# A change to a kernel

A Trainium2 kernel in raw Bass. Each change is traced through the code before it is run; then its result is given, and at the end why.

## The inputs

From the reference program:

~~~python
kernel_name = 'mk_vit_tower_postln_d4_tok_img256_r4_822c09'
~~~

The reference program's inputs, by name, type and shape:

~~~text
x: float32 [16, 3, 96, 96]
L0_tok_W: float32 [64, 768]
L0_tok_b: float32 [64]
L0_attn_ln_w: float32 [64]
L0_attn_ln_b: float32 [64]
L0_attn_Wu: float32 [64, 128]
L0_attn_bu: float32 [128]
L0_attn_Wv: float32 [64, 128]
L0_attn_bv: float32 [128]
L0_attn_Wbase: float32 [64, 128]
L0_attn_bbase: float32 [128]
L0_attn_q_w: float32 [1, 128]
L0_attn_q_b: float32 [1, 128]
L0_attn_k_w: float32 [1, 128]
L0_attn_k_b: float32 [1, 128]
L0_attn_w_rel: float32 [2047]
L0_attn_Wo: float32 [128, 64]
L0_attn_bo: float32 [64]
L0_ffn_gate_w: float32 [64, 8]
L0_ffn_gate_b: float32 [8]
L0_ffn_w1: float32 [8, 64, 256]
L0_ffn_b1: float32 [8, 256]
L0_ffn_w2: float32 [8, 256, 64]
L0_ffn_b2: float32 [8, 64]
L1_attn_nu_log: float32 [64]
L1_attn_theta_log: float32 [64]
L1_attn_gamma_log: float32 [64]
L1_attn_B_re: float32 [64, 64]
L1_attn_B_im: float32 [64, 64]
L1_attn_C_re: float32 [64, 64]
L1_attn_C_im: float32 [64, 64]
L1_ffn_router_w: float32 [8, 64]
L1_ffn_w1: float32 [8, 64, 64]
L1_ffn_b1: float32 [8, 64]
L1_ffn_w2: float32 [8, 64, 64]
L1_ffn_b2: float32 [8, 64]
L2_attn_Wq: float32 [64, 64]
L2_attn_Wk: float32 [64, 64]
L2_attn_Wv: float32 [64, 64]
L2_attn_Wo: float32 [64, 64]
L2_ffn_gamma: float32 [64]
L2_ffn_beta: float32 [64]
L2_ffn_Wr: float32 [64, 8]
L2_ffn_br: float32 [8]
L2_ffn_W1: float32 [8, 64, 128]
L2_ffn_b1: float32 [8, 128]
L2_ffn_W2: float32 [8, 128, 64]
L2_ffn_b2: float32 [8, 64]
L3_attn_W: float32 [64, 64]
L3_ffn_W1: float32 [64, 256]
L3_ffn_b1: float32 [256]
L3_ffn_Wg: float32 [256, 8]
L3_ffn_bg: float32 [8]
L3_ffn_Wd: float32 [8, 256, 64]
L3_ffn_bd: float32 [8, 64]
~~~

## The kernel

This version passes the check below. Parts that the changes do not touch are left out, as marked.

~~~python
from contextlib import ExitStack
import numpy as np
import concourse.bass as bass
from concourse import mybir
ALU = mybir.AluOpType
ACT = mybir.ActivationFunctionType
AX = mybir.AxisListType.X
F32 = mybir.dt.float32
BF16 = mybir.dt.bfloat16
I32 = mybir.dt.int32
P = 128
IMAGES, SIDE, PATCH, CHANNELS = 16, 96, 16, 3
POS = (SIDE // PATCH) ** 2
TOK = IMAGES * POS
D = 64
HALF = TOK // 2
TT, NT = 96, HALF // 96
PER = IMAGES // 2
IN_K = CHANNELS * PATCH * PATCH // P
E = 8
CAP = -(-5 * TOK // (4 * E))
MPE = 1024
HEADS, DH, TOP = 4, 16, 8
SPAD = 40
QT = 5
FT = 5
NEG = -1.0e30
EPS = 1e-5
FMAX = 3.4028234e38
PI = float(np.pi)
WIDTHS = [
# ... lines 32 to 45 left out
OFF = {}
# ... lines 47 to 50 left out
WCOLS = _at
GROUPS = {"tok": ("tok_w", "gamma_log"), "a0": ("bu", "bo_row"), "f0": ("gate_w", "w1_0"), "f0b": ("w2_0", "w2_0"),
          "cen": ("lru_c1", "b2_2"), "r1": ("lru_b1", "w1_1"), "r2": ("wq2", "w1_2"), "r3": ("W3", "Wd")}
CONST_WIDTHS = [("ident", P), ("ident2", P), ("centre", P), ("mean", 2), ("rope_c", POS), ("rope_s", POS), ("sign", 1),
                ("first", E)]
COFF = {}
_at = 0
for _name, _w in CONST_WIDTHS:
    COFF[_name] = (_at, _at + _w)
    _at += _w
CCOLS = _at
BCONST_WIDTHS = [("ones_tri", 2 * TT), ("ident", P), ("id2", D), ("selk", QT * P)]
BOFF = {}
_at = 0
for _name, _w in BCONST_WIDTHS:
    BOFF[_name] = (_at, _at + _w)
    _at += _w
BCOLS = _at
SEL1, SEL2 = 2 * E * P, E * P
SEMS = """tok_w const bconst sels maskk patch0 patch1 patch2 patch3 patch4 patch5
w_a0 w_f0 w_f0b w_cen w_r1 w_r2 w_r3
rows_c wo_c cen_c rows_zero still topped replaced filled idrep
acc sq xc var ve rs bc hp xn
dve_step act_step pool_step
lru_exp lru_ang lru_sin lru_tab
proj_base proj_base_sw proj_v proj_u silu_base silu_v silu_u rope_in q_ready k_ready qk_done kern_ready ctx_done uc_ready
logits exp_in exp_out onehot counted comb_split comb_turned comb_t ctf_ready gates z_done act_out gated y_done
guard_read guarded
lru_u lru_w
k_done q_done v2_done q_hi q_parts k_parts k_bounce k_bcast v2_ready score_mm score_red exp2_in exp2_out
prob2 prob2_t prob2_copied ctx2_done ctx2_ready
x3_done x3_ready s3_done h3_t h3_copied exp3_in exp3_out p3_ready p3_t p3_copied
h3_ready y3_done comb3_done g3_turned g3_ready hres
ln_stat ln_aggr stored""".split()
def tower(nc, patches, weights, consts, bconsts, sels, maskk, scratch, out):
    with ExitStack() as ctx:
        def sb(name, shape, dt=F32):
            return ctx.enter_context(nc.sbuf_tensor(name, shape, dt))
        S = {n: ctx.enter_context(nc.semaphore(n)) for n in SEMS}
        X = sb("patch_sb", [P, IN_K, TOK])
        WT = sb("weights_sb", [P, WCOLS])
        CT = sb("consts_sb", [P, CCOLS])
        BT = sb("bconsts_sb", [P, BCOLS], BF16)
        SL = sb("selectors", [P, SEL1 + SEL2], BF16)
        def w(name, rows=P, r0=0):
            a, b = OFF[name]
            return WT[r0:r0 + rows, a:b]
        def c(name, rows=P, r0=0):
            a, b = COFF[name]
            return CT[r0:r0 + rows, a:b]
        def cb(name, rows=P, r0=0):
            a, b = BOFF[name]
            return BT[r0:r0 + rows, a:b]
        HP = sb("h", [P, HALF])
        XN = sb("xn", [P, HALF])
        XC = sb("centred", [P, HALF])
        SQ = sb("squares", [P, HALF])
        VE = sb("var_eps", [TT, 4 * NT])
        RS = sb("rstd", [TT, 4 * NT])
# ... lines 110 to 113 left out
        V = sb("v_sb", [P, 8, P])
        QP, QS, KP, KS = (sb(n, [P, TOK]) for n in ("qp", "qs", "kp", "ks"))
        QF, KF = sb("q_rot", [P, TOK]), sb("k_rot", [P, TOK])
        ST, KT = sb("s_biased", [P, 8, POS]), sb("kernel_T", [P, 8, POS])
        UC = sb("u_ctx", [P, TOK])
# ... lines 119 to 126 left out
        CTF = sb("combine_parts_T32", [P, HALF])
        idle_in = sb("idle_operand", [P, 512], BF16)
        RING, GRING = 8, 4
        HR = sb("hidden", [P, RING, 2, HALF])
        HG = sb("hidden_gated", [P, GRING, 2, HALF])
        RY = sb("guard_y", [P, HALF])
# ... lines 133 to 138 left out
        Cin, Sin, Cout, Sout = (sb(n, [P, POS]) for n in ("rot_in_c", "rot_in_s", "rot_out_c", "rot_out_s"))
        rr = sb("decay", [P, TOK])
        ua, ub = sb("lru_ua", [P, TOK]), sb("lru_ub", [P, TOK])
        wst = sb("lru_state", [P, TOK])
        WC, WS = sb("lru_wc", [P, TOK]), sb("lru_ws", [P, TOK])
        QA = sb("q_parts12", [P, QT * P], BF16)
        QB = sb("q_part3_sel", [P, QT * P], BF16)
        q2b = sb("q2_tmp", [D, QT * P], BF16)
        qres = sb("q_rest", [P, QT * P])
        KB = sb("k_parts_img", [P, POS * D], BF16)
        k1f = sb("k_rest", [TT, NT * P])
        kp3 = sb("k_parts_tok", [TT, 3, NT * P], BF16)
        SC = sb("scores", [P, QT, HEADS, SPAD])
        REP = sb("scores_rest", [P, QT, HEADS, SPAD])
        PR = sb("probs", [P, QT, HEADS, 64])
        top = sb("top8", [P, QT, HEADS, 8])
        d20 = [sb(f"row_stat{i}", [P, QT * HEADS]) for i in range(2)]
        PT = sb("probs_T", [P, 2, QT * P])
        VB = sb("v_blockdiag", [P, 2, IMAGES, 2 * DH])
        CX = sb("ctx2_sb", [P, HALF])
        XT = sb("x3_T", [P, HALF])
        E3 = sb("exp3_sb", [P, 8, POS])
        S3 = sb("s3_sb", [P, 8, POS])
        r3 = [sb(f"row3_{i}", [P, 8]) for i in range(3)]
        ET = sb("probs3_T", [POS, 8, P])
        HB = sb("h_by_image", [POS, PER, P])
        HH = HR[:, 0:2, :, :].rearrange("p c h n -> p c (h n)")
        G3 = sb("gates3_T", [E, FT, P])
        YM = X[:, :, :].rearrange("p k t -> p (k t)")[:, 0:FT * E * D].rearrange("p (i e d) -> p i e d", e=E, d=D)
        YR = sb("y3_sum", [P, FT, D])
        R = sb("residual", [P, FT, D])
        stat = sb("ln_stat_sb", [P, FT, 6])
        mv = sb("ln_mean_var", [P, FT, 2])
        O = sb("out_sb", [P, FT, D])
        warm = sb("table_warm", [1, 1])
        PS = ctx.enter_context(nc.psum_tensor("ps", [P, 8, 512], F32))
        ZA, ZB, G, YB, MB = 0, 2, 4, 6, 7
        def two(bank, rows=P, r0=0):
            return PS[r0:r0 + rows, bank:bank + 2, 0:HALF]
        def flat2(bank, n, rows=P):
            return PS[0:rows, bank:bank + 2, :].rearrange("p b f -> p (b f)")[:, 0:n]
        def halves(ap):
            return ap.rearrange("p (h n) -> p h n", h=2)
        psY = PS[:, YB, 0:HALF]
        psVar = PS[0:TT, G, 0:2 * NT]
        psBC = PS[:, G + 1, 0:HALF]
        psBC2 = PS[:, G, 0:HALF]
        psL = PS[0:TT, MB, 0:2 * NT * E].rearrange("p (i e) -> p i e", e=E)
        psN = PS[0:TT, MB, 64:64 + 2 * NT * E].rearrange("p (i e) -> p i e", e=E)
        psCT = PS[0:6 * E, MB, 128:128 + HALF // 2].bitcast(BF16)
        def cols(t):
            return slice(t * TT, (t + 1) * TT)
        def rows(h):
            return slice(h * 64, h * 64 + 64)
        def img(b):
            return (b % 2) * 64, b // 2
        FFN = {0: (2 * E, lambda ch: ch // 2), 1: (E // 2, lambda ch: ch), 2: (E, lambda ch: ch)}
        BASE = {0: 0, 1: 2 * E, 2: 2 * E + E // 2}
        GBASE = {0: 0, 1: E, 2: E + E // 2}
        CHUNKS = 2 * E + E // 2 + E
        block = ctx.enter_context(nc.Block())
        @block.sync
        def _(sp):
            def load(group, sem):
                a, b = OFF[GROUPS[group][0]][0], OFF[GROUPS[group][1]][1]
                sp.dma_start(WT[:, a:b], weights[:, a:b]).then_inc(S[sem], 16)
            load("tok", "tok_w")
            for k in range(IN_K):
                sp.dma_start(X[:, k, :], patches[k]).then_inc(S[f"patch{k}"], 16)
            sp.dma_start(CT[:, :], consts).then_inc(S["const"], 16)
            load("a0", "w_a0")
            load("f0", "w_f0")
            sp.dma_start(BT[:, :], bconsts).then_inc(S["bconst"], 16)
            sp.wait_ge(S["rows_zero"], 3)
            sp.dma_start(SL[0:6 * E, :], sels).then_inc(S["sels"], 16)
            load("f0b", "w_f0b")
# ... lines 215 to 227 left out
            for i in range(4):
                at = (i // 2) * HALF + (i % 2) * P
                sp.dma_start(out[at:at + P, :], O[:, i, :]).then_inc(S["stored"], 16)
            for h in range(2):
                sp.dma_start(out[h * HALF + 2 * P:(h + 1) * HALF, :], O[32 * h:32 * h + 32, 4, :]).then_inc(S["stored"], 16)
            sp.wait_ge(S["stored"], 6 * 16)
        @block.gpsimd
        def _(pool):
            steps = [0]
            def link(ins):
                steps[0] += 1
                ins.then_inc(S["pool_step"], 1)
                pool.wait_ge(S["pool_step"], steps[0])
            def rstd(k):
                pool.wait_ge(S["ve"], k + 1)
                n = 4 * NT if k == 5 else 2 * NT
                pool.tensor_tensor(RS[:, 0:n], VE[:, 0:n], mhalf[0:TT, 0:n], ALU.pow).then_inc(S["rs"], 1)
            def gates32(n):
                pool.wait_ge(S["comb_t"], n + 1)
                pool.tensor_copy(CTF[0:6 * E, :], CT3[0:6 * E, :]).then_inc(S["ctf_ready"], 1)
# ... lines 248 to 251 left out
            for n, (t, value) in enumerate(fills):
                pool.memset(t, value).then_inc(S["filled"], 1)
            pool.wait_ge(S["filled"], len(fills))
            pool.wait_ge(S["lru_exp"], 2)
            link(pool.tensor_scalar(par[:, 4:5], par[:, 2:3], 1.0 / (2 * PI), None, ALU.mult))
# ... lines 257 to 268 left out
            pool.tensor_copy(KB[0:64, :].rearrange("p (s e) -> p s e", s=POS),
                             cb("id2", 64).unsqueeze(1).to_broadcast([64, POS, D])).then_inc(S["idrep"], 1)
            pool.wait_ge(S["idrep"], 1)
            pool.tensor_copy(QB[64:120, :], cb("selk", 56, 64)).then_inc(S["idrep"], 1)
            pool.wait_ge(S["idrep"], 2)
            rstd(1)
            gates32(0)
# ... lines 276 to 278 left out
            link(pool.tensor_scalar(tt1[:, 0:1], par[:, 6:7], par[:, 6:7], -2.0, ALU.mult, ALU.mult))
            link(pool.tensor_scalar(ck[:, 1:2], tt1[:, 0:1], 1.0, None, ALU.add))
            known = 1
            while known < POS - 1:
                n = min(known, POS - 1 - known)
                cz, sz = ck[:, known:known + 1], sk[:, known:known + 1]
                cj, sj = ck[:, 1:n + 1], sk[:, 1:n + 1]
                new = slice(known + 1, known + n + 1)
                link(pool.tensor_scalar(tt1[:, 0:n], sj, sz, None, ALU.mult))
                link(pool.tensor_scalar(tt2[:, 0:n], sj, cz, None, ALU.mult))
                link(pool.tensor_scalar(ck[:, new], cj, cz, None, ALU.mult))
                link(pool.tensor_scalar(sk[:, new], cj, sz, None, ALU.mult))
                link(pool.tensor_tensor(ck[:, new], ck[:, new], tt1[:, 0:n], ALU.subtract))
                link(pool.tensor_tensor(sk[:, new], sk[:, new], tt2[:, 0:n], ALU.add))
                known += n
            pool.tensor_scalar(Cin[:, :], ck[:, :], par[:, 3:4], None, ALU.mult).then_inc(S["lru_tab"], 1)
            pool.tensor_scalar(Sin[:, :], sk[:, :], par[:, 3:4], c("sign"), ALU.mult, ALU.mult).then_inc(S["lru_tab"], 1)
            pool.tensor_scalar(Cout[:, :], ck[:, :], c("sign"), None, ALU.mult).then_inc(S["lru_tab"], 1)
            pool.tensor_scalar(Sout[:, :], sk[:, :], -1.0, None, ALU.mult).then_inc(S["lru_tab"], 1)
            rstd(2)
            rstd(3)
            gates32(1)
            rstd(4)
            rstd(5)
            gates32(2)
            rstd(6)
            rstd(7)
            pool.wait_ge(S["ve"], 9)
            pool.tensor_tensor(m6[5][:, 0:FT], m6[4][:, 0:FT], mhalf[:, 0:FT], ALU.pow).then_inc(S["rs"], 1)
        @block.tensor
        def _(pe):
            mm = pe.matmul
            def idle(n, bank):
                for _ in range(n):
                    mm(PS[:, bank, :], idle_in[:, 0:P], idle_in[:, :], start=True, stop=True)
            def variance(k):
                idle(1, ZA)
                pe.wait_ge(S["sq"], k + 1)
                for t in range(NT):
                    last = mm(psVar[:, 2 * t:2 * t + 2], SQ[:, cols(t)], c("mean"), start=True, stop=True)
                last.then_inc(S["var"], 1)
            def broadcast(dst, at):
                for t in range(NT):
                    for h in range(2):
                        last = mm(dst[rows(h), cols(t)], RS[:, at + 2 * t + h:at + 2 * t + h + 1].to_broadcast([TT, D]),
                                  c("ident", TT)[:, 0:TT], start=True, stop=True)
                last.then_inc(S["bc"], 1)
            def spread(k):
                idle(4, ZA)
                pe.wait_ge(S["rs"], k + 1)
                broadcast(psBC, 0)
                idle(2, ZA)
            def residual(name, stop=False):
                mm(psY, c(name), HP[:, :], start=True, stop=stop, skip_group_check=True)
            def logits(n, src, weight):
                for t in range(NT):
                    last = mm(PS[0:TT, MB, 2 * E * t:2 * E * (t + 1)], src[:, cols(t)], w(weight), start=True, stop=True)
                last.then_inc(S["logits"], 1)
            def ffn(n, src):
# ... lines 338 to 341 left out
                def up(ch):
                    z = ZA if ch % 2 == 0 else ZB
                    if ch >= 2:
                        pe.wait_ge(S["act_out"], BASE[n] + ch - 1)
                    for h in range(2):
                        last = mm(PS[:, z + h, 0:HALF], w1[rows(h), ch, :], src[rows(h), :], start=True, stop=True)
                    last.then_inc(S["z_done"], 1)
                def gate(g, before):
                    for h in range(2):
                        if before > 0:
                            pe.wait_ge(S["gated"], 2 * (BASE[n] + before - 1) + h + 1)
                        mm(PS[:, G + h, 0:HALF], sel[:, g, h, :], CT3[:, :], start=True, stop=True)\
                            .then_inc(S["gates"], 1)
                def down(ch):
                    pe.wait_ge(S["gated"], 2 * (BASE[n] + ch) + 2)
                    for h in range(2):
                        last = mm(PS[rows(h), YB, 0:HALF], w2[:, ch, :], HG[:, ch % GRING, h, :],
                                  start=False, stop=(ch == chunks - 1), skip_group_check=True)
                    last.then_inc(S["y_done"], 1)
# ... lines 361 to 395 left out
                down(chunks - 1)
            pe.wait_ge(S["still"], 1)
            pe.wait_ge(S["rows_c"], 2)
            pe.wait_ge(S["filled"], 1)
            mm(psY, w("tok_b_row", 1), ones[0:1, :], start=True, stop=False, skip_group_check=True)
            tokw = w("tok_w").rearrange("p (k d) -> p k d", k=IN_K)
# ... lines 402 to 447 left out
            pe.wait_ge(S["silu_u"], 1)
            pe.wait_ge(S["wo_c"], 1)
            pe.wait_ge(S["hp"], 1)
            residual("ident")
# ... lines 452 to 473 left out
            for bank, name in ((ZA, "lru_b1"), (ZB, "lru_b2")):
                for h in range(2):
                    last = mm(PS[:, bank + h, 0:HALF], w(name)[rows(h), :], HP[rows(h), :], start=True, stop=True)
                last.then_inc(S["lru_u"], 1)
            pe.wait_ge(S["cen_c"], 1)
            residual("ident")
            idle(9, MB)
# ... lines 481 to 496 left out
            for t in range(NT):
                last = mm(PS[0:TT, ZA, t * P:(t + 1) * P], HP[:, cols(t)], w("wk"), start=True, stop=True)
            last.then_inc(S["k_done"], 1)
            for h in range(2):
                last = mm(PS[:, ZB + h, 0:HALF], w("wq2")[rows(h), :],
                          HP[rows(h), :].rearrange("p (b n) -> p n b", n=POS), start=True, stop=True)
            last.then_inc(S["q_done"], 1)
            for b8 in range(PER):
                for hp in range(2):
                    for h in range(2):
                        last = mm(PS[hp * 64:hp * 64 + POS, G + h, b8 * 32:(b8 + 1) * 32],
                                  HP[rows(h), b8 * POS:(b8 + 1) * POS],
                                  w("wv2")[rows(h), hp * 32:(hp + 1) * 32], start=True, stop=True)
            last.then_inc(S["v2_done"], 1)
            residual("ident")
            idle(8, MB)
            pe.wait_ge(S["q_parts"], 3)
            idle(4, MB)
            pe.wait_ge(S["idrep"], 2)
            pe.wait_ge(S["maskk"], 16)
            pe.wait_ge(S["k_bcast"], 16)
            n = 0
            for j in range(QT):
                for g in range(j + 1):
                    keys = min(8, POS - 8 * g)
                    if n >= 4:
                        pe.wait_ge(S["score_red"], n - 3)
                    k2 = 120 if g == j else 112
                    mm(PS[:, n % 4, 0:keys * D].rearrange("p (s e) -> p s e", e=D), QA[:, j * P:(j + 1) * P],
                       cb("id2").unsqueeze(1).to_broadcast([P, keys, D]), start=True, stop=False)
                    mm(PS[:, n % 4, 0:keys * D], QB[0:k2, j * P:(j + 1) * P],
                       KB[0:k2, g * 8 * D:(g * 8 + keys) * D], start=False, stop=True).then_inc(S["score_mm"], 1)
                    n += 1
            pe.wait_ge(S["score_red"], n)
            idle(7, MB)
            pe.wait_ge(S["topped"], QT * HEADS)
            idle(7, MB)
            pe.wait_ge(S["replaced"], QT * HEADS)
            idle(7, MB)
            pe.wait_ge(S["exp2_in"], 1)
            idle(4, MB)
            pe.wait_ge(S["exp2_out"], 1)
            idle(7, MB)
            pe.wait_ge(S["prob2"], 1)
            for pair in range(2):
                z = flat2(ZA if pair == 0 else ZB, QT * P)
                for j in range(QT):
                    last = pe.transpose(z[:, j * P:(j + 1) * P],
                                        PR[:, j, 2 * pair:2 * pair + 2, :].rearrange("p h s -> p (h s)"), c("ident"))
                last.then_inc(S["prob2_t"], 1)
            pe.wait_ge(S["prob2_copied"], 2)
            pe.wait_ge(S["v2_ready"], 4)
            for b8 in range(PER):
                for pair in range(2):
                    for h in range(2):
                        src = PT[:, pair, :].rearrange("p (j h n b) -> p h b j n", j=QT, h=2, b=8)
                        last = mm(PS[h * 64 + pair * 32:h * 64 + pair * 32 + 32, MB, b8 * SPAD:(b8 + 1) * SPAD]
                                  .rearrange("p (j n) -> p j n", j=QT),
                                  VB[:, pair, h * PER + b8, :], src[:, h, b8], start=True, stop=True)
            last.then_inc(S["ctx2_done"], 1)
            idle(2, ZA)
            pe.wait_ge(S["ctx2_ready"], 1)
            mm(psY, w("wo2"), CX[:, :], start=False, stop=True, skip_group_check=True).then_inc(S["acc"], 1)
            variance(5)
            pe.wait_ge(S["rs"], 6)
            broadcast(psBC2, 2 * NT)
            spread(5)
            pe.wait_ge(S["xn"], 2)
# ... lines 565 to 570 left out
            pe.wait_ge(S["hp"], 7)
            mm(PS[:, ZB, 0:HALF], w("W3"), HP[:, :], start=True, stop=True).then_inc(S["x3_done"], 1)
            for b8 in range(PER):
                last = pe.transpose(PS[0:POS, G + b8 // 4, (b8 % 4) * P:(b8 % 4 + 1) * P],
                                    HP[:, b8 * POS:(b8 + 1) * POS], c("ident"))
            last.then_inc(S["h3_t"], 1)
            residual("ident")
# ... lines 578 to 609 left out
            def tok3(i, ch):
                return HH[:, ch, i * P:min(TOK, (i + 1) * P)]
            def n3(i):
                return P if i < 4 else 64
# ... lines 614 to 644 left out
        def _(act):
            steps = [0]
            def link(ins):
                steps[0] += 1
                ins.then_inc(S["act_step"], 1)
                act.wait_ge(S["act_step"], steps[0])
            def square(k, sem, count):
                act.wait_ge(S[sem], count)
                act.activation(SQ[:, :], psY, ACT.Square).then_inc(S["sq"], 1)
            def table(func):
                act.activation(warm[:, :], warm[:, :], func)
            def hidden(n, func, chunk):
                for ch in chunk:
                    at = BASE[n] + ch
                    act.wait_ge(S["z_done"], at + 1)
                    if at >= RING:
                        act.wait_ge(S["gated"], 2 * (at - RING) + 2)
                    act.activation(HR[:, at % RING, :, :], two(ZA if ch % 2 == 0 else ZB), func,
                                   bias=w(f"b1_{n}")[:, ch:ch + 1]).then_inc(S["act_out"], 1)
            act.wait_ge(S["tok_w"], 16)
            link(act.activation(par[:, 0:1], w("nu"), ACT.Exp))
            link(act.activation(par[:, 1:2], par[:, 0:1], ACT.Exp, scale=-1.0))
            act.activation(par[:, 2:3], w("theta"), ACT.Exp).then_inc(S["lru_exp"], 1)
            act.activation(par[:, 3:4], w("gamma_log"), ACT.Exp).then_inc(S["lru_exp"], 1)
            act.wait_ge(S["lru_ang"], 1)
            act.activation(par[:, 5:6], par[:, 4:5], ACT.Sin).then_inc(S["lru_sin"], 1)
            act.activation(par[:, 6:7], par[:, 4:5], ACT.Sin, scale=0.5).then_inc(S["lru_sin"], 1)
            act.wait_ge(S["filled"], 6)
            table(ACT.Silu)
            square(0, "acc", 1)
            act.wait_ge(S["w_a0"], 16)
            act.wait_ge(S["proj_base"], 1)
            act.activation(halves(B1[:, :]), two(ZA), ACT.Silu, bias=w("bbase")).then_inc(S["silu_base"], 1)
            act.wait_ge(S["proj_base_sw"], 1)
            act.activation(halves(B2[:, :]), two(G), ACT.Silu, bias=w("bbase_sw")).then_inc(S["silu_base"], 1)
# ... lines 680 to 683 left out
            act.wait_ge(S["proj_v"], 1)
            act.activation(V[:, :, :].rearrange("p q e -> p (q e)"), flat2(ZB, 8 * P), ACT.Silu)\
               .then_inc(S["silu_v"], 1)
            act.wait_ge(S["proj_u"], 1)
            act.activation(halves(U[:, :]), two(YB), ACT.Silu, bias=w("bu")).then_inc(S["silu_u"], 1)
            table(ACT.Exp)
            square(1, "acc", 2)
            act.wait_ge(S["exp_in"], 1)
            act.activation(ex[0:TT, :, :], t8[0][0:TT, :, :], ACT.Exp).then_inc(S["exp_out"], 1)
            act.wait_ge(S["w_f0"], 16)
            hidden(0, ACT.Relu, range(2 * E))
            table(ACT.Gelu)
            square(2, "acc", 3)
            square(3, "acc", 4)
            act.wait_ge(S["w_r1"], 16)
            hidden(1, ACT.Gelu, range(1))
            act.wait_ge(S["exp_in"], 2)
            act.activation(m6[2][0:TT, :], m6[1][0:TT, :], ACT.Tanh, scale=0.5).then_inc(S["exp_out"], 1)
            hidden(1, ACT.Gelu, range(1, E // 2))
            table(ACT.Exp)
            square(4, "y_done", BASE[2])
            act.wait_ge(S["v2_done"], 1)
            for hp in range(2):
                for h in range(2):
                    act.activation(VB[hp * 64:hp * 64 + POS, :, h * PER:(h + 1) * PER, hp * DH:(hp + 1) * DH],
                                   PS[hp * 64:hp * 64 + POS, G + h, 0:256].rearrange("p (b a d) -> p a b d", a=2, d=DH),
                                   ACT.Copy).then_inc(S["v2_ready"], 1)
            act.wait_ge(S["exp2_in"], 1)
            act.activation(SC[:, :, :, :], SC[:, :, :, :], ACT.Exp).then_inc(S["exp2_out"], 1)
            table(ACT.Gelu)
            act.wait_ge(S["prob2_t"], 2)
            act.activation(PT[:, 1, :], flat2(ZB, QT * P), ACT.Copy).then_inc(S["prob2_copied"], 1)
            act.wait_ge(S["ctx2_done"], 1)
            act.activation(CX[:, :].rearrange("p (b n) -> p b n", n=POS),
                           PS[:, MB, 0:PER * SPAD].rearrange("p (b n) -> p b n", n=SPAD)[:, :, 0:POS],
                           ACT.Copy).then_inc(S["ctx2_ready"], 1)
            square(5, "acc", 5)
            act.wait_ge(S["w_r2"], 16)
            hidden(2, ACT.Gelu, range(1))
            act.wait_ge(S["exp_in"], 3)
            act.activation(m6[2][0:TT, :], m6[1][0:TT, :], ACT.Tanh, scale=0.5).then_inc(S["exp_out"], 1)
            hidden(2, ACT.Gelu, range(1, E))
            table(ACT.Exp)
            square(6, "y_done", CHUNKS)
            act.wait_ge(S["x3_done"], 1)
            act.activation(XT[:, :], PS[:, ZB, 0:HALF], ACT.Copy).then_inc(S["x3_ready"], 1)
            act.wait_ge(S["h3_t"], 1)
            act.activation(HB[:, :, :].rearrange("p b d -> p (b d)"), flat2(G, PER * P, POS), ACT.Copy)\
               .then_inc(S["h3_copied"], 1)
            act.wait_ge(S["exp3_in"], 1)
            act.activation(E3[:, :, :], S3[:, :, :], ACT.Exp, scale=float(D) ** -0.5).then_inc(S["exp3_out"], 1)
            table(ACT.Gelu)
            act.wait_ge(S["p3_t"], 1)
            act.activation(ET[:, :, :].rearrange("p q t -> p (q t)"), flat2(ZB, 8 * P, POS), ACT.Copy)\
               .then_inc(S["p3_copied"], 1)
            square(7, "acc", 6)
# ... lines 740 to 746 left out
            act.wait_ge(S["exp_in"], 4)
            act.activation(ex[:, 0:FT, :], t8[0][:, 0:FT, :], ACT.Exp).then_inc(S["exp_out"], 1)
            act.wait_ge(S["g3_turned"], 1)
            act.activation(G3[:, 0:4, :].rearrange("p i t -> p (i t)"), PS[0:E, MB, 0:512], ACT.Copy)\
               .then_inc(S["g3_ready"], 1)
            act.wait_ge(S["g3_turned"], 2)
            act.activation(G3[:, 4, 0:64], PS[0:E, MB, 0:64], ACT.Copy).then_inc(S["g3_ready"], 1)
        @block.vector
        def _(dve):
            steps = [0]
            def step(ins):
                steps[0] += 1
                ins.then_inc(S["dve_step"], 1)
            def sync():
                dve.wait_ge(S["dve_step"], steps[0])
            def link(ins):
                step(ins)
                sync()
            def centre_rows(a, parts, groups, sem):
                x = WT[0:parts, a:a + groups * D].rearrange("p (g d) -> p g d", d=D)
                link(dve.tensor_reduce(csum[0:parts, 0:groups], x, AX, ALU.add))
                sums = csum[0:parts, 0:groups].unsqueeze(2).to_broadcast([parts, groups, D])
                dve.scalar_tensor_tensor(x, sums, -1.0 / D, x, ALU.mult, ALU.add).then_inc(S[sem], 1)
            def variance(k):
                dve.wait_ge(S["sq"], k + 1)
                dve.tensor_copy(XC[:, :], psY).then_inc(S["xc"], 1)
                dve.wait_ge(S["var"], k + 1)
                if k == 5:
                    step(dve.tensor_scalar(VE[:, 2 * NT:4 * NT], psVar, 1.0 + EPS, EPS * EPS, ALU.mult, ALU.add))
                    sync()
                dve.tensor_scalar(VE[:, 0:2 * NT], psVar, EPS, None, ALU.add).then_inc(S["ve"], 1)
            def normalise(k, dst, sem):
                dve.wait_ge(S["bc"], k + 1 if k < 5 else k + 2)
                dve.tensor_tensor(dst, XC[:, :], psBC, ALU.mult).then_inc(S[sem], 1)
            def col(x, p, n):
                return x[0:p, 0:n].unsqueeze(2).to_broadcast([p, n, E])
            def t_(x, p, n):
                return x[0:p, 0:n, :]
            def top_first(dst, score, best, tmp, mxi, p, n):
                link(dve.tensor_tensor(t_(tmp, p, n), t_(score, p, n), col(best, p, n), ALU.is_equal))
                link(dve.tensor_tensor(t_(tmp, p, n), t_(tmp, p, n),
                                       c("first", p).unsqueeze(1).to_broadcast([p, n, E]), ALU.mult))
                link(dve.tensor_reduce(mxi[0:p, 0:n], t_(tmp, p, n), AX, ALU.max))
                link(dve.tensor_tensor(t_(dst, p, n), t_(tmp, p, n), col(mxi, p, n), ALU.is_equal))
            def split_gates(n):
                link(dve.tensor_copy(comb3[:, :, 0:E], comb[0:TT, :, :]))
                link(dve.tensor_tensor(t8[1][0:TT, :, :], comb[0:TT, :, :], comb3[:, :, 0:E], ALU.subtract))
                link(dve.tensor_copy(comb3[:, :, E:2 * E], t8[1][0:TT, :, :]))
                dve.tensor_tensor(comb3[:, :, 2 * E:3 * E], t8[1][0:TT, :, :], comb3[:, :, E:2 * E],
                                  ALU.subtract).then_inc(S["comb_split"], 1)
                dve.wait_ge(S["comb_turned"], n + 1)
                dve.tensor_copy(CT3[0:6 * E, :], psCT).then_inc(S["comb_t"], 1)
            def top2(n):
# ... lines 800 to 803 left out
                link(dve.tensor_reduce(m6[4][0:p, :], lg[0:p, :, :], AX, ALU.max))
                dve.tensor_tensor(m6[1][0:p, :], m6[4][0:p, :], m6[0][0:p, :], ALU.subtract).then_inc(S["exp_in"], 1)
                top_first(t8[3], lg, m6[4], t8[1], m6[3], p, k)
                dve.wait_ge(S["exp_out"], n + 1)
# ... lines 808 to 813 left out
            def gate_hidden(n):
                chunks, gate_of = FFN[n]
                for ch in range(chunks):
                    at = BASE[n] + ch
                    dve.wait_ge(S["act_out"], at + 1)
                    if at >= GRING:
                        dve.wait_ge(S["y_done"], at - GRING + 1)
                    for h in range(2):
                        dve.wait_ge(S["gates"], 2 * (GBASE[n] + gate_of(ch)) + h + 1)
                        dve.tensor_tensor(HG[:, at % GRING, h, :], HR[:, at % RING, h, :], PS[:, G + h, 0:HALF], ALU.mult)\
                           .then_inc(S["gated"], 1)
            dve.memset(idle_in[:, :], 0.0).then_inc(S["still"], 1)
            dve.memset(SL[:, :], 0.0).then_inc(S["rows_zero"], 1)
            dve.memset(CT3[:, :], 0.0).then_inc(S["rows_zero"], 1)
            dve.memset(CTF[:, :], 0.0).then_inc(S["rows_zero"], 1)
            dve.wait_ge(S["tok_w"], 16)
            centre_rows(OFF["tok_w"][0], P, IN_K, "rows_c")
            dve.wait_ge(S["rows_c"], 1)
            centre_rows(OFF["tok_b_row"][0], 1, 2, "rows_c")
            variance(0)
# ... lines 834 to 836 left out
            dve.wait_ge(S["hp"], 1)
            dve.tensor_scalar(XN[:, :], QF[:, 0:HALF], w("ln_w"), w("ln_b"), ALU.mult, ALU.add).then_inc(S["xn"], 1)
            dve.wait_ge(S["w_a0"], 16)
            centre_rows(OFF["Wo"][0], P, 1, "dve_step")
# ... lines 841 to 845 left out
            def imgs(x):
                return x[:, :].rearrange("p (b n) -> p b n", b=IMAGES)
            def parity(x):
                return x[:, :].rearrange("p (q a n) -> p a q n", a=2, n=POS)
# ... lines 850 to 852 left out
            link(dve.tensor_tensor(imgs(QS), imgs(QS), tab_s, ALU.mult))
            dve.tensor_tensor(QF[:, :], QP[:, :], QS[:, :], ALU.add).then_inc(S["q_ready"], 1)
            dve.wait_ge(S["rope_in"], 3)
            step(dve.tensor_tensor(imgs(KP), imgs(KP), tab_c, ALU.mult))
            dve.wait_ge(S["rope_in"], 4)
            link(dve.tensor_tensor(imgs(KS), imgs(KS), tab_s, ALU.mult))
            dve.tensor_tensor(KF[:, :], KP[:, :], KS[:, :], ALU.add).then_inc(S["k_ready"], 1)
            dve.wait_ge(S["qk_done"], 1)
            s8 = PS[:, ZA, 0:8 * POS].rearrange("p (q m) -> p q m", q=8)
# ... lines 862 to 871 left out
            def router(n, scaled):
                p, k = TT, 2 * NT
                dve.wait_ge(S["logits"], n + 1)
                if scaled is not None:
                    dve.wait_ge(S["rs"], scaled + 1)
                    link(dve.tensor_tensor(lg[0:p, :, :], psL, col(RS, p, k), ALU.mult))
                if n == 0:
                    link(dve.tensor_tensor(lg[0:p, :, :], lg[0:p, :, :],
                                           w("gb0", p).unsqueeze(1).to_broadcast([p, k, E]), ALU.add))
                if n == 2:
                    link(dve.tensor_tensor(lg[0:p, :, :], psL,
                                           w("br", p).unsqueeze(1).to_broadcast([p, k, E]), ALU.add))
# ... lines 884 to 912 left out
            def by_image(ap):
                return ap[:, :].rearrange("p (h b n) -> p h b n", h=2, b=8)
            def over_images(tab):
                return tab[:, :].unsqueeze(1).unsqueeze(1).to_broadcast([P, 2, 8, POS])
# ... lines 917 to 931 left out
            dve.wait_ge(S["k_done"], 1)
            psK = PS[0:TT, ZA, 0:NT * P].rearrange("p (t h e) -> p h t e", t=NT, h=2)
            def by_half(x):
                return x.rearrange("p (h t e) -> p h t e", h=2, t=NT)
            dve.tensor_copy(by_half(kp3[:, 0, :]), psK).then_inc(S["k_parts"], 1)
            dve.wait_ge(S["k_parts"], 1)
            link(dve.tensor_tensor(by_half(k1f[:, :]), psK, by_half(kp3[:, 0, :]), ALU.subtract))
            dve.tensor_copy(kp3[:, 1, :], k1f[:, :]).then_inc(S["k_parts"], 1)
            dve.wait_ge(S["k_parts"], 2)
            dve.tensor_tensor(kp3[:, 2, :], k1f[:, :], kp3[:, 1, :], ALU.subtract).then_inc(S["k_parts"], 1)
            def slots(x, r0=0, n=P):
                return x[r0:r0 + n, :].rearrange("p (j h r) -> p h j r", j=QT, h=2)
            dve.wait_ge(S["q_done"], 1)
            psQ = PS[:, ZB:ZB + 2, 0:320].rearrange("p h (j r) -> p h j r", j=QT)
            dve.tensor_copy(slots(QA), psQ).then_inc(S["q_hi"], 1)
            dve.wait_ge(S["q_hi"], 1)
            link(dve.tensor_tensor(slots(qres), psQ, slots(QA), ALU.subtract))
            dve.tensor_copy(QA[64:128, :], qres[64:128, :]).then_inc(S["q_parts"], 1)
            dve.wait_ge(S["q_parts"], 1)
            dve.tensor_copy(q2b[:, :], qres[0:64, :]).then_inc(S["q_parts"], 1)
            dve.wait_ge(S["q_parts"], 2)
            dve.tensor_tensor(QB[0:64, :], qres[0:64, :], q2b[:, :], ALU.subtract).then_inc(S["q_parts"], 1)
            n = 0
            for j in range(QT):
                for g in range(j + 1):
                    keys = min(8, POS - 8 * g)
                    dve.wait_ge(S["score_mm"], n + 1)
                    dve.tensor_reduce(SC[:, j, :, 8 * g:8 * g + keys].rearrange("p h s -> p s h"),
                                      PS[:, n % 4, 0:keys * D].rearrange("p (s h d) -> p s h d", h=HEADS, d=DH),
                                      AX, ALU.max).then_inc(S["score_red"], 1)
                    n += 1
            dve.wait_ge(S["score_red"], n)
            for j in range(QT):
                for h in range(HEADS):
                    dve.max(top[:, j, h, :], SC[:, j, h, :]).then_inc(S["topped"], 1)
            dve.wait_ge(S["topped"], QT * HEADS)
            for j in range(QT):
                for h in range(HEADS):
                    dve.match_replace(REP[:, j, h, :], top[:, j, h, :], SC[:, j, h, :], 3 * NEG)\
                        .then_inc(S["replaced"], 1)
            dve.wait_ge(S["replaced"], QT * HEADS)
            sc20 = SC[:, :, :, :].rearrange("p j h s -> p (j h) s")
            rep20 = REP[:, :, :, :].rearrange("p j h s -> p (j h) s")
            pr20 = PR[:, :, :, 0:SPAD].rearrange("p j h s -> p (j h) s")
            def row20(x):
                return x.unsqueeze(2).to_broadcast([P, QT * HEADS, SPAD])
            link(dve.tensor_tensor(rep20, sc20, rep20, ALU.not_equal))
            dve.tensor_tensor(sc20, sc20, row20(top[:, :, :, 0].rearrange("p j h -> p (j h)")), ALU.subtract)\
               .then_inc(S["exp2_in"], 1)
            dve.wait_ge(S["exp2_out"], 1)
            link(dve.tensor_tensor(pr20, sc20, rep20, ALU.mult))
            link(dve.tensor_reduce(d20[0][:, :], pr20, AX, ALU.add))
            link(dve.reciprocal(d20[1][:, :], d20[0][:, :]))
            dve.tensor_tensor(pr20, pr20, row20(d20[1][:, :]), ALU.mult).then_inc(S["prob2"], 1)
            dve.wait_ge(S["prob2_t"], 1)
            dve.tensor_copy(PT[:, 0, :], flat2(ZA, QT * P)).then_inc(S["prob2_copied"], 1)
            variance(5)
            dve.wait_ge(S["bc"], 6)
            link(dve.tensor_tensor(XN[:, :], XC[:, :], psBC2, ALU.mult))
            dve.tensor_scalar(XN[:, :], XN[:, :], w("gam2"), w("bet2"), ALU.mult, ALU.add).then_inc(S["xn"], 1)
            normalise(5, HP[:, :], "hp")
            router(2, None)
            top2(2)
            gate_hidden(2)
            variance(6)
            normalise(6, HP[:, :], "hp")
            dve.wait_ge(S["s3_done"], 1)
            s3 = PS[:, ZA:ZA + 2, 0:4 * POS].rearrange("p h (q m) -> p h q m", q=4)
            def row3(x):
                return x[:, :].rearrange("p (h q) -> p h q", h=2).unsqueeze(3).to_broadcast([P, 2, 4, POS])
            def by3(x):
                return x[:, :, :].rearrange("p (h q) m -> p h q m", h=2)
            link(dve.tensor_reduce(r3[0][:, :].rearrange("p (h q) -> p h q", h=2), s3, AX, ALU.max))
            dve.tensor_tensor(by3(S3), s3, row3(r3[0]), ALU.subtract).then_inc(S["exp3_in"], 1)
            dve.wait_ge(S["exp3_out"], 1)
            link(dve.tensor_reduce(r3[1][:, :], E3[:, :, :], AX, ALU.add))
            link(dve.reciprocal(r3[2][:, :], r3[1][:, :]))
            dve.tensor_tensor(by3(E3), by3(E3), row3(r3[2]), ALU.mult).then_inc(S["p3_ready"], 1)
            variance(7)
# ... lines 1011 to 1014 left out
            link(dve.tensor_reduce(m6[0][:, 0:FT], lg[:, 0:FT, :], AX, ALU.max))
            dve.tensor_tensor(t8[0][:, 0:FT, :], lg[:, 0:FT, :], col(m6[0], P, FT), ALU.subtract).then_inc(S["exp_in"], 1)
            top_first(t8[2], lg, m6[0], t8[1], m6[1], P, FT)
            dve.wait_ge(S["exp_out"], 4)
# ... lines 1019 to 1038 left out
            dve.wait_ge(S["ln_aggr"], FT)
            dve.tensor_scalar(m6[4][:, 0:FT], mv[:, :, 1], EPS, None, ALU.add).then_inc(S["ve"], 1)
            dve.wait_ge(S["rs"], 9)
            for i in range(FT):
                p = P if i < 4 else 64
                dve.tensor_scalar(O[0:p, i, :], R[0:p, i, :], mv[0:p, i, 0:1], m6[5][0:p, i:i + 1],
                                  ALU.subtract, ALU.mult).then_inc(S["hp"], 1)
def _constants():
    cst = np.zeros((P, CCOLS), np.float32)
    bcs = np.zeros((P, BCOLS), np.float32)
    def put(dst, off, name, a, r0=0):
        s, e = off[name]
        dst[r0:r0 + a.shape[0], s:e] = a.reshape(a.shape[0], -1)
# ... lines 1052 to 1062 left out
    put(cst, COFF, "first", np.tile(E - np.arange(E), (P, 1)))
# ... lines 1064 to 1069 left out
    put(bcs, BOFF, "selk", np.tile((np.arange(IMAGES)[:, None] == image) & real, (3, 1)).astype(np.float32), 64)
# ... lines 1071 to 1082 left out
def _pack(i):
    pk = np.zeros((P, WCOLS), np.float32)
    def put(name, a, r0=0):
        s, e = OFF[name]
        pk[r0:r0 + a.shape[0], s:e] = a.reshape(a.shape[0], -1)
    def col(name, a):
        put(name, a.reshape(-1, 1))
    def both(name, a):
        put(name, a)
        put(name, a, 64)
    def diag(name, a):
        r, n = a.shape
        s, e = OFF[name]
        pk[0:r, s:s + n] = a
        pk[r:2 * r, s + n:e] = a
    def over(name, a):
        put(name, np.tile(a.reshape(1, -1), (P, 1)))
    def swap(a):
        return np.concatenate([a[..., 64:], a[..., :64]], -1)
    put("tok_w", i["L0_tok_W"].T.reshape(IN_K, P, D).transpose(1, 0, 2))
    put("tok_b_row", np.tile(i["L0_tok_b"], 2).reshape(1, -1))
# ... lines 1104 to 1119 left out
    at = np.arange(POS)
    both("bias_rel", i["L0_attn_w_rel"][MPE - 1 + at[:, None] - at[None, :]])
    put("Wo", i["L0_attn_Wo"])
    put("bo_row", np.tile(i["L0_attn_bo"], 2).reshape(1, -1))
    def parts(name, b2):
        diag(name, np.tile(b2, (3, 1)))
# ... lines 1126 to 1162 left out
def kernel(**inputs):
# ... lines 1164 to 1178 left out
    args = [nc.dram_tensor(n, a.shape, mybir.dt.from_np(a.dtype), kind="ExternalInput").ap()
            for n, a in arrays.items()]
    scratch = nc.dram_tensor("k_scratch", (3, TOK, D), BF16, kind="Internal").ap()
    out = nc.dram_tensor("out_0", (TOK, D), F32, kind="ExternalOutput").ap()
# ... lines 1183 to 1186 left out
~~~

## The check

Each version is built for the chip and then run in the instruction-level simulator with its race detector on. The run must end, and the outputs must be finite and agree with the reference within bounds. A version can fail by a data race, a semaphore race, a deadlock, NaN or inf, wrong values, a read of memory that it has not written, or a refusal by the build. The simulator fills memory that was never written with NaN and refuses most reads of bytes that still belong to an earlier tile.

## Change 1, to the kernel above

~~~diff
--- before.py
+++ after.py
@@ -69,7 +69,7 @@
 SEL1, SEL2 = 2 * E * P, E * P
 SEMS = """tok_w const bconst sels maskk patch0 patch1 patch2 patch3 patch4 patch5
 w_a0 w_f0 w_f0b w_cen w_r1 w_r2 w_r3
-rows_c wo_c cen_c rows_zero still topped replaced filled idrep
+rows_c wo_c cen_c rows_zero still topped replaced masked filled idrep
 acc sq xc var ve rs bc hp xn
 dve_step act_step pool_step
 lru_exp lru_ang lru_sin lru_tab
@@ -151,6 +151,7 @@
         SC = sb("scores", [P, QT, HEADS, SPAD])
         REP = sb("scores_rest", [P, QT, HEADS, SPAD])
         PR = sb("probs", [P, QT, HEADS, 64])
+        EX2 = sb("exp2_sb", [P, QT, HEADS, SPAD])
         top = sb("top8", [P, QT, HEADS, 8])
         d20 = [sb(f"row_stat{i}", [P, QT * HEADS]) for i in range(2)]
         PT = sb("probs_T", [P, 2, QT * P])
@@ -193,6 +194,12 @@
         def img(b):
             return (b % 2) * 64, b // 2
         FFN = {0: (2 * E, lambda ch: ch // 2), 1: (E // 2, lambda ch: ch), 2: (E, lambda ch: ch)}
+        def probs_turned(t):
+            at = (G, 256 * t) if t < 4 else (ZA, 0)
+            return flat2(at[0], 1024)[:, at[1]:at[1] + 2 * P].rearrange("p (a q) -> p a q", a=2)
+        TILES = [4, 3, 2, 1, 0]
+        def score_groups(t):
+            return [(sum(j + 1 for j in TILES[:t]) + g, g, min(8, POS - 8 * g)) for g in range(TILES[t] + 1)]
         BASE = {0: 0, 1: 2 * E, 2: 2 * E + E // 2}
         GBASE = {0: 0, 1: E, 2: E + E // 2}
         CHUNKS = 2 * E + E // 2 + E
@@ -299,6 +306,19 @@
             rstd(3)
             gates32(1)
             rstd(4)
+            for t in range(QT):
+                j = TILES[t]
+                pool.wait_ge(S["topped"], HEADS * (t + 1))
+                pool.tensor_tensor(EX2[:, j, :, :], SC[:, j, :, :],
+                                   top[:, j, :, 0].unsqueeze(2).to_broadcast([P, HEADS, SPAD]), ALU.subtract)\
+                    .then_inc(S["exp2_in"], 1)
+                if t < QT - 1:
+                    pool.wait_ge(S["replaced"], HEADS * (t + 1))
+                    pool.tensor_tensor(REP[:, j, :, :], REP[:, j, :, :],
+                                       top[:, j, :, 0].unsqueeze(2).to_broadcast([P, HEADS, SPAD]), ALU.subtract)\
+                        .then_inc(S["exp2_in"], 1)
+                    pool.wait_ge(S["exp2_out"], 2 * t + 2)
+                    pool.tensor_tensor(EX2[:, j, :, :], EX2[:, j, :, :], REP[:, j, :, :], ALU.subtract).then_inc(S["masked"], 1)
             rstd(5)
             gates32(2)
             rstd(6)
@@ -515,10 +535,9 @@
             pe.wait_ge(S["idrep"], 2)
             pe.wait_ge(S["maskk"], 16)
             pe.wait_ge(S["k_bcast"], 16)
-            n = 0
-            for j in range(QT):
-                for g in range(j + 1):
-                    keys = min(8, POS - 8 * g)
+            def scores(t):
+                j = TILES[t]
+                for n, g, keys in score_groups(t):
                     if n >= 4:
                         pe.wait_ge(S["score_red"], n - 3)
                     k2 = 120 if g == j else 112
@@ -526,26 +545,22 @@
                        cb("id2").unsqueeze(1).to_broadcast([P, keys, D]), start=True, stop=False)
                     mm(PS[:, n % 4, 0:keys * D], QB[0:k2, j * P:(j + 1) * P],
                        KB[0:k2, g * 8 * D:(g * 8 + keys) * D], start=False, stop=True).then_inc(S["score_mm"], 1)
-                    n += 1
-            pe.wait_ge(S["score_red"], n)
-            idle(7, MB)
-            pe.wait_ge(S["topped"], QT * HEADS)
-            idle(7, MB)
-            pe.wait_ge(S["replaced"], QT * HEADS)
-            idle(7, MB)
-            pe.wait_ge(S["exp2_in"], 1)
-            idle(4, MB)
-            pe.wait_ge(S["exp2_out"], 1)
-            idle(7, MB)
-            pe.wait_ge(S["prob2"], 1)
-            for pair in range(2):
-                z = flat2(ZA if pair == 0 else ZB, QT * P)
-                for j in range(QT):
-                    last = pe.transpose(z[:, j * P:(j + 1) * P],
-                                        PR[:, j, 2 * pair:2 * pair + 2, :].rearrange("p h s -> p (h s)"), c("ident"))
+            def turn(t):
+                pe.wait_ge(S["prob2"], t + 1)
+                for pair in range(2):
+                    last = pe.transpose(probs_turned(t)[:, pair, :],
+                                        PR[:, TILES[t], 2 * pair:2 * pair + 2, :].rearrange("p h s -> p (h s)"), c("ident"))
                 last.then_inc(S["prob2_t"], 1)
-            pe.wait_ge(S["prob2_copied"], 2)
             pe.wait_ge(S["v2_ready"], 4)
+            for t in range(QT):
+                scores(t)
+                if t >= 2:
+                    turn(t - 2)
+            turn(QT - 2)
+            idle(5, MB)
+            turn(QT - 1)
+            idle(2, MB)
+            pe.wait_ge(S["prob2_copied"], QT)
             for b8 in range(PER):
                 for pair in range(2):
                     for h in range(2):
@@ -708,11 +723,18 @@
                     act.activation(VB[hp * 64:hp * 64 + POS, :, h * PER:(h + 1) * PER, hp * DH:(hp + 1) * DH],
                                    PS[hp * 64:hp * 64 + POS, G + h, 0:256].rearrange("p (b a d) -> p a b d", a=2, d=DH),
                                    ACT.Copy).then_inc(S["v2_ready"], 1)
-            act.wait_ge(S["exp2_in"], 1)
-            act.activation(SC[:, :, :, :], SC[:, :, :, :], ACT.Exp).then_inc(S["exp2_out"], 1)
+            def probs_copy(t):
+                act.wait_ge(S["prob2_t"], t + 1)
+                act.activation(PT[:, :, TILES[t] * P:(TILES[t] + 1) * P], probs_turned(t), ACT.Copy)\
+                   .then_inc(S["prob2_copied"], 1)
+            for t in range(QT):
+                for n, x in enumerate((EX2, REP) if t < QT - 1 else (EX2,)):
+                    act.wait_ge(S["exp2_in"], 2 * t + n + 1)
+                    act.activation(x[:, TILES[t], :, :], x[:, TILES[t], :, :], ACT.Exp).then_inc(S["exp2_out"], 1)
+                if t >= 1:
+                    probs_copy(t - 1)
             table(ACT.Gelu)
-            act.wait_ge(S["prob2_t"], 2)
-            act.activation(PT[:, 1, :], flat2(ZB, QT * P), ACT.Copy).then_inc(S["prob2_copied"], 1)
+            probs_copy(QT - 1)
             act.wait_ge(S["ctx2_done"], 1)
             act.activation(CX[:, :].rearrange("p (b n) -> p b n", n=POS),
                            PS[:, MB, 0:PER * SPAD].rearrange("p (b n) -> p b n", n=SPAD)[:, :, 0:POS],
@@ -951,40 +973,36 @@
             dve.tensor_copy(q2b[:, :], qres[0:64, :]).then_inc(S["q_parts"], 1)
             dve.wait_ge(S["q_parts"], 2)
             dve.tensor_tensor(QB[0:64, :], qres[0:64, :], q2b[:, :], ALU.subtract).then_inc(S["q_parts"], 1)
-            n = 0
-            for j in range(QT):
-                for g in range(j + 1):
-                    keys = min(8, POS - 8 * g)
+            def over_keys(x):
+                return x.unsqueeze(2).to_broadcast([P, HEADS, SPAD])
+            def normalised(t):
+                j = TILES[t]
+                dve.wait_ge(S["masked"], t + 1)
+                link(dve.tensor_reduce(d20[0][:, j * HEADS:(j + 1) * HEADS], EX2[:, j, :, :], AX, ALU.add))
+                link(dve.reciprocal(d20[1][:, j * HEADS:(j + 1) * HEADS], d20[0][:, j * HEADS:(j + 1) * HEADS]))
+                dve.tensor_tensor(PR[:, j, :, 0:SPAD], EX2[:, j, :, :], over_keys(d20[1][:, j * HEADS:(j + 1) * HEADS]),
+                                  ALU.mult).then_inc(S["prob2"], 1)
+            for t in range(QT):
+                j = TILES[t]
+                for n, g, keys in score_groups(t):
                     dve.wait_ge(S["score_mm"], n + 1)
                     dve.tensor_reduce(SC[:, j, :, 8 * g:8 * g + keys].rearrange("p h s -> p s h"),
                                       PS[:, n % 4, 0:keys * D].rearrange("p (s h d) -> p s h d", h=HEADS, d=DH),
                                       AX, ALU.max).then_inc(S["score_red"], 1)
-                    n += 1
-            dve.wait_ge(S["score_red"], n)
-            for j in range(QT):
+                dve.wait_ge(S["score_red"], n + 1)
                 for h in range(HEADS):
                     dve.max(top[:, j, h, :], SC[:, j, h, :]).then_inc(S["topped"], 1)
-            dve.wait_ge(S["topped"], QT * HEADS)
-            for j in range(QT):
+                dve.wait_ge(S["topped"], HEADS * (t + 1))
                 for h in range(HEADS):
                     dve.match_replace(REP[:, j, h, :], top[:, j, h, :], SC[:, j, h, :], 3 * NEG)\
                         .then_inc(S["replaced"], 1)
-            dve.wait_ge(S["replaced"], QT * HEADS)
-            sc20 = SC[:, :, :, :].rearrange("p j h s -> p (j h) s")
-            rep20 = REP[:, :, :, :].rearrange("p j h s -> p (j h) s")
-            pr20 = PR[:, :, :, 0:SPAD].rearrange("p j h s -> p (j h) s")
-            def row20(x):
-                return x.unsqueeze(2).to_broadcast([P, QT * HEADS, SPAD])
-            link(dve.tensor_tensor(rep20, sc20, rep20, ALU.not_equal))
-            dve.tensor_tensor(sc20, sc20, row20(top[:, :, :, 0].rearrange("p j h -> p (j h)")), ALU.subtract)\
-               .then_inc(S["exp2_in"], 1)
-            dve.wait_ge(S["exp2_out"], 1)
-            link(dve.tensor_tensor(pr20, sc20, rep20, ALU.mult))
-            link(dve.tensor_reduce(d20[0][:, :], pr20, AX, ALU.add))
-            link(dve.reciprocal(d20[1][:, :], d20[0][:, :]))
-            dve.tensor_tensor(pr20, pr20, row20(d20[1][:, :]), ALU.mult).then_inc(S["prob2"], 1)
-            dve.wait_ge(S["prob2_t"], 1)
-            dve.tensor_copy(PT[:, 0, :], flat2(ZA, QT * P)).then_inc(S["prob2_copied"], 1)
+                if t > 0:
+                    normalised(t - 1)
+            dve.wait_ge(S["replaced"], HEADS * QT)
+            link(dve.tensor_tensor(REP[:, j, :, :], SC[:, j, :, :], REP[:, j, :, :], ALU.not_equal))
+            dve.wait_ge(S["exp2_out"], 2 * QT - 1)
+            dve.tensor_tensor(EX2[:, j, :, :], EX2[:, j, :, :], REP[:, j, :, :], ALU.mult).then_inc(S["masked"], 1)
+            normalised(QT - 1)
             variance(5)
             dve.wait_ge(S["bc"], 6)
             link(dve.tensor_tensor(XN[:, :], XC[:, :], psBC2, ALU.mult))
~~~

### Trace

1. The hunks in order.
 - SEMS gains `masked`; SBUF gains `EX2` [P,5,4,40] fp32.
 - `probs_turned`, `TILES` and `score_groups` set the PSUM places and the tile order.
 - Pool gains a per-tile loop between `rstd(4)` and `rstd(5)`, touching EX2, REP, SC, top, `exp2_in`, `masked`.
 - PE: scores per tile on banks 0-3, `turn` on banks 4, 5 and 0; the `v2_ready` wait moves up; `prob2_copied` is waited to 5.
 - ACT: nine small Exps and five copies into PT.
 - DVE: scores, max, match_replace and normalise per tile.

2. Score counts. `score_groups` gives n = 0..4 for t=0 (j=4), 5..8 for t=1, 9..11 for t=2, 12..13 for t=3, 14 for t=4. PE waits `score_red` >= n-3 for n >= 4: n=4 waits 1, n=9 waits 6, n=14 waits 11. Each frees bank n%4, since reduction n-4 is the one counted. DVE waits `score_mm` >= n+1 in the same order. After the inner loop n is the last index, so `dve.wait_ge(S["score_red"], n + 1)` waits 5, 9, 12, 14, 15. These are exact.

3. SC to max. `topped` rises by 4 per tile, and DVE waits `HEADS * (t + 1)` before match_replace reads top. Keys a tile does not write (columns 8..39 for j=0) must come from an earlier fill. The fill list is left out; the old whole-row max read the same columns, and the changed code neither removes a fill nor writes SC earlier than before.

4. `exp2_in`. Pool increments 1 and 2 at t=0, 5 and 6 at t=2, 7 and 8 at t=3, and 9 at t=4. ACT waits `2 * t + n + 1`: 1, 2, then 5, 6, last 9. EX2's increment precedes REP's on a FIFO queue. Pool waits `topped` before reading SC and top, and `replaced` >= 4(t+1) before rewriting REP. DVE and Pool may read SC together, and both only read.

5. `exp2_out` and `masked`. ACT's increments are 2t+1 and 2t+2, the last 9. Pool waits 2, 4, 6, 8, covering both operands of `EX2 - REP`. DVE waits `2 * QT - 1` = 9 for tile 0. Can Pool's fourth `masked` and DVE's fifth be confused? DVE at t=4 runs `normalised(3)`, which waits `masked` >= 4, before it increments to 5. Each value therefore has one possible source. The Pool cores' lack of a barrier does not bite: each elementwise operation stays in its own partitions, and the in-place reuse passes through ACT's semaphore.

6. Arithmetic. In REP the top eight hold 3*NEG = -3e30, so after subtracting the maximum, Exp gives 0. Every other entry goes through the same subtraction and Exp as EX2, so `EX2 - REP` leaves the kept exponentials and exact zeros elsewhere. Masked keys near -1e30 give 0 in both. Tile 0 uses `not_equal` and a product, as the old code did, with REP untouched by Pool at t=4. The denominator contains the row maximum's exponential of 1. Values and finiteness hold.

7. Deadlock. ACT at t runs Exp(t), then copy(t-1), which needs `turn(t-1)`. PE issues that after `scores(t+1)`. Those matmuls need DVE reductions of tile t+1, which come after `normalised(t-1)`, needing Pool's mask t-1 and Exp(t-1), already done by ACT. With t=1: copy(0) needs turn(0), after scores(2); DVE reaches tile 2 after normalised(0), needing exp2_out 2. With t=3: copy(2) needs turn(2), after scores(4); DVE reaches tile 4 after normalised(2), needing exp2_out 6, which ACT gave at t=2. The tail: Exp(4) needs `topped` 20 and, in ACT's order, copy(2) before it; then turn(3), copy(3), DVE's product, turn(4), copy(4). No cycle appears.

8. PSUM places. `flat2(G, 1024)` with 256*t puts turns 0 and 1 in bank 4, and turns 2 and 3 in bank 5; turn 4 takes bank 0, columns 0-255. Banks 4 and 5 held V2, whose reads by ACT are closed by `pe.wait_ge(S["v2_ready"], 4)` before any score. Bank 0 was last scored at n=12; `prob2` >= 5 lies behind its reduction. Transposes clear bits only in their own bank, where no accumulation is open; psY in bank 6 stays untouched.

9. Does `turn(1)`, writing bank 4 columns 256-511, follow ACT's copy(0) of columns 0-255? PE waits `score_red` 9 and 10 and `prob2` >= 2. The latter goes back to `masked` 2 and `exp2_out` 4, which ACT signals before copy(0). No semaphore orders the copy before turn(1); turn(3) against copy(2) in bank 5 is the same. The bytes are disjoint, but the Trainium skill says PSUM should be guarded by bank and quadrant, since simultaneous access by two engines is an error even at other columns. This is a real gap in ordering, yet a conflict needs overlap in time.

10. Timing of that gap. After turn(0), DVE must do the remaining work of tile 2: three reductions of up to 512 elements, four max, four match_replace, then the sum, reciprocal and product of `normalised(1)`. Each full reduction costs over half a microsecond. Copy(0) is 256 elements, about 0.4 µs by the ScalarE PSUM figures, and starts once ACT's fourth Exp and turn(0) are done. From that fourth Exp, turn(1) still lies behind a Pool subtraction and three DVE instructions. For turn(3) the margin is similar: Pool subtraction, reduce, reciprocal, product against one copy. The accesses are unlikely to meet.

11. Layout and new operands. PT receives [P,2,128] at columns j*128, matching the old per-pair `z[:, j*P:(j+1)*P]`. The ctx2 matmuls wait `prob2_copied` >= 5, so all of PT is there. PR columns 40..63 are still unwritten by the changed lines and were read by the old transposes too; their fill is among the omitted lines. Pool touches only SBUF, so the rule that keeps GpSimd out of PSUM is not broken. EX2 adds 3200 bytes per partition; the omitted widths prevent a total. EX2 is written whole per tile (160 columns) before its first Exp. ACT's square(5) comes after its last copy, so later use of bank G for psVar is ordered.

12. Weighing. Counts, values and progress all close. The riskiest new access is turn(1) or turn(3) against the preceding ACT copy in the same bank: the bytes are disjoint by `256 * t`, and only the long chain through `pe.wait_ge(S["prob2"], t + 1)` separates them in time. If the bank is checked by ordering rather than by bytes or overlap, the failure would be a race. The forecast is a pass, with that doubt weighing heavily.

Verdict before the run: it passes the check (chance of passing: 60 in 100).

### Result

The version failed with a data race.

~~~text
PsumBankConflict: PSUM bank conflict (core 0): PE WRITE(ps) and the earlier Activation READ(ps) both use PSUM bank 4, partitions 0-31, and nothing orders them: the earlier instruction is Activation instruction #54 and engine PE is only synchronized with Activation instructions through #53.
Prior Instruction I-1265 : ACT Activation wait:S[prob2_t]>=1 out=[dt.float32@probs_T_set+512:[[1280, 128], [640, 2], [1, 128]]] in=[dt.float32@ps_set+2048:[[4096, 128], [1, 256]], 0, 1, 0] func=ActivationFunctionType.Copy  update:S[prob2_copied]++1
Current Instruction I-816 :  PE Matmult wait:S[prob2]>=2 out=[dt.float32@ps_set+2304:[[4096, 128], [1, 128]]] in=[dt.float32@consts_sb_set:[[467, 128], [1, 128]], dt.float32@probs_set+768:[[1280, 128], [1, 128]]] start_tensor_calc=True stop_tensor_calc=True is_transpose=True tile_size=(128, 128) tile_position=(0, 0) 
~~~

## Trying a fix

Steps 9 and 10 already found this fault. PE's write at `ps_set+2304` is `turn(1)`, waiting `S[prob2]>=2`; Activation #54 is `copy(0)`, reading 256 columns at `ps_set+2048`, both in bank 4. PE is synchronized only through #53, the fourth Exp. `turn(3)` repeats it against `copy(2)` in bank 5.

~~~diff
--- before.py
+++ after.py
@@ -196,5 +196,5 @@
         FFN = {0: (2 * E, lambda ch: ch // 2), 1: (E // 2, lambda ch: ch), 2: (E, lambda ch: ch)}
         def probs_turned(t):
-            at = (G, 256 * t) if t < 4 else (ZA, 0)
+            at = (G, 512 * (t % 2) + 256 * (t // 2)) if t < 4 else (ZA, 0)
             return flat2(at[0], 1024)[:, at[1]:at[1] + 2 * P].rearrange("p (a q) -> p a q", a=2)
         TILES = [4, 3, 2, 1, 0]
~~~

Turns 0 and 2 now use bank 4, turns 1 and 3 bank 5. `turn(2)` waits `prob2` 3, hence `masked` 3 and `exp2_out` 6, which ACT gives after `copy(0)`; `turn(3)` likewise reaches `exp2_out` 8, after `copy(1)`. No wait or count is added, the largest offset ends at column 1024, and both banks were freed by `v2_ready`. The remaining risk is a second fault in the omitted lines or in the new Pool work. Chance of passing: 88 in 100.

The patched version passed the check.

The run confirms that placing turns 0 and 2 in bank 4 and turns 1 and 3 in bank 5 passes the check; the patched version was not run on a chip. The patch cures the fault for both pairs, adds no wait and gives up no part of the change. The order now rests on the chain through `exp2_out`, so a later change to ACT's loop must keep it.

## Why change 1 failed

Two engines' accesses to PSUM are kept apart by bank and quadrant, as the message and the Trainium skill's PSUM page have it. Before the change, DVE copied pair 0 from banks 0-1 while PE turned pair 1 into banks 2-3. On a chip the skill page gives an error and wrong data if the accesses overlap in time; whether this chain ever lets them meet is not shown.

The trace in hindsight. Step 9 found the exact pair: "No semaphore orders the copy before turn(1)", and the second pair, `turn(3)` against copy(2) in bank 5. The verdict failed in steps 10 and 12. Step 10 closed the gap with duration estimates: "The accesses are unlikely to meet". It rested on the end of step 9, "yet a conflict needs overlap in time", although the check runs a race detector and fails a version for a data race; the message reports the pair because "nothing orders them", with no word of timing.

Step 12 then left open whether the bank is checked by ordering, though the skill's rule of guarding by bank and quadrant had been cited in step 9. The patched version has neither gap: `turn(1)` and `turn(3)` no longer share a bank with the copy just before them.

Step 7 is false in one point that does not touch its conclusion: it says that the matmuls of `scores(t+1)` "need DVE reductions of tile t+1". Their waits `score_red` >= n-3 reach only reductions of earlier tiles: n = 9 to 11 wait for 6 to 8, which are reductions of t=1.

To carry over. When more than one engine uses PSUM, as when a buffer is split into per-tile pieces, trace the waits before each access, read or write, back to the last instruction of every other engine that touched the same bank and quadrant. If such an instruction is not covered, neither disjoint columns nor a timing estimate closes the step.
